# A change to a kernel

A Trainium2 kernel in raw Bass. Each change is traced through the code before it is run; then its result is given, and at the end why.

## The inputs

The reference program's inputs, by name, type and shape:

~~~text
x: float32 [128, 64, 256]
adj: int32 [128, 64, 64]
L0_gnn_W_proj: float32 [256, 256]
L0_gnn_W_att: float32 [8, 64]
L0_gnn_b_att: float32 [8]
L1_gnn_attn_w: float32 [3, 512]
L1_gnn_attn_b: float32 [3]
L1_gnn_W1: float32 [3, 256, 1024]
L1_gnn_b1: float32 [3, 1024]
L1_gnn_W2: float32 [3, 1024, 256]
L1_gnn_b2: float32 [3, 256]
L1_gnn_g1: float32 [3, 256]
L1_gnn_beta1: float32 [3, 256]
L1_gnn_g2: float32 [3, 256]
L1_gnn_beta2: float32 [3, 256]
~~~

## The kernel

This version passes the check below. Parts that the changes do not touch are left out, as marked.

~~~python
from contextlib import ExitStack
import concourse.bass as bass
from concourse import mybir
F32 = mybir.dt.float32
F32R = mybir.dt.float32r
I32 = mybir.dt.int32
ALU = mybir.AluOpType
ACT = mybir.ActivationFunctionType
AX = mybir.AxisListType.X
P = 128
NEG = -1e30
SLOPE = 0.2
EPS = 1e-5
def at_least(eng, sem, value):
    if not isinstance(value, int) or value > 0:
        eng.wait_ge(sem, value)
def pause(eng, sem, value, own):
    if not isinstance(value, int) or value > 0:
        eng.wait_ge(sem, value)
        eng.sem_inc(own, 1)
class Steps:
    def __init__(self, eng, sem, per):
        self.eng, self.sem, self.per, self.base, self.k = eng, sem, per, 0, 0
    def unit(self, n):
        assert self.k in (0, self.per), self.k
        self.base, self.k = n * self.per, 0
# ... lines 27 to 29 left out
    def done(self, instruction):
        self.k += 1
        instruction.then_inc(self.sem, 1)
    def wait(self):
        self.eng.wait_ge(self.sem, self.base + self.k)
def graph_net(nc, x, adj, w_proj, w_att, b_att, attn_w, attn_b, w1, b1, w2, b2, g1, beta1, g2, beta2, out):
    B, N, D = x.shape
    H, K2 = w_att.shape
    HK = K2 // 2
    L, _, F = w1.shape
    NT = B * N // P
    GPT = P // N
    KD = D // P
    CF = F // P
    TG = 4
    NG = NT // TG
    TOK = TG * P
    QG = 4
    LAPS = NG // QG
    SLOTS = L * QG
    WC = D + 2 * H
    HC = HK + 1
# ... lines 52 to 58 left out
    def row(ap, n):
        return ap.rearrange("(a n) -> a n", a=1).broadcast_to([P, n])
    ctx = ExitStack()
    with ctx:
        def sb(name, shape, dt=F32, where=None):
            return (where or ctx).enter_context(nc.sbuf_tensor(name, shape, dt))
        def sem(name):
            return ctx.enter_context(nc.semaphore(name))
        bank = [ctx.enter_context(nc.psum_tensor(f"bank{i}", [P, 512], F32)) for i in range(6)]
        heads2 = ctx.enter_context(nc.psum_tensor("bank6_7", [P, 2, 512], F32))
        bank += [heads2[:, 0, :], heads2[:, 1, :]]
        ident = sb("ident", [P, P])
        node_of = sb("node_of", [P, N])
        same_graph = sb("same_graph", [P, P])
        minus_half = sb("minus_half", [P, TG])
        w1_hi, w1_lo = (sb(n, [P, L, KD, F], F32R) for n in ("w1_hi", "w1_lo"))
# ... lines 75 to 80 stand in the diff
        XR = QG * TG
        xin = sb("xin", [P, XR, D])
        adjin = sb("adjin", [P, XR, N], I32)
        x_cur = xin[:].rearrange("p (g t) d -> p g t d", g=QG)
        adj_raw = adjin[:].rearrange("p (g t) j -> p g t j", g=QG)
# ... lines 86 to 89 left out
        raw = sb("raw_weights", [P, L, KD * F])
        raw_end = raw[:].rearrange("p l f -> p (l f)")
        TP = TG // 2
        def in_raw(at, *shape):
# ... lines 94 to 99 left out
        mask = in_raw(0, QG, TG * N).rearrange("p g (t j) -> p g t j", t=TG)
        x_other = in_raw(1024, 2, TP * D).rearrange("p g (t d) -> p g t d", t=TP)
        diag_hi, diag_lo = (sb(n, [P, TG, N], F32R) for n in ("diag_hi", "diag_lo"))
        mask_sum = in_raw(2048, TG, N)
        scored2, leaky2, shifted2 = (in_raw(at, TG, N) for at in (2560, 2816, 3072))
# ... lines 105 to 109 left out
        ve_a, ve_f, ng_a, ng_f = (sb(n, [P, TG]) for n in ("ve_a", "ve_f", "ng_a", "ng_f"))
        rs_a, rs_f, nm_a, nm_f = (sb(n, [P, TG]) for n in ("rs_a", "rs_f", "nm_a", "nm_f"))
        first = ExitStack()
        second = ExitStack()
# ... lines 114 to 120 stand in the diff
            s_w2, s_ready = sem("w2_loaded"), sem("w2_seen")
            s_col, s_rows, s_cat, s_batt = sem("columns_loaded"), sem("rows_loaded"), sem("wcat_loaded"), sem("batt_loaded")
            s_fill, s_const, s_same = sem("consts_filled"), sem("consts_made"), sem("same_graph_made")
            s_su = sem("wcat_steps")
            s_bias, s_b1, s_beta = sem("bias_products"), sem("bias_kept"), sem("beta_parts_made")
            s_whi, s_wlo, s_w2lo = sem("weight_hi"), sem("w1_lo_made"), sem("w2_lo_made")
            W1P, W2P = KD * F // 4, L * CF * D // (NT - 16)
            hrelu = sb("hrelu", [P, 2, D], where=first)
            hT = sb("hT", [P, 2, D], where=first)
            xh = sb("xh", [P, 4, H, HC], where=first)
            xh_other = sb("xh_other", [P, 4, HP, HC], where=first)
            src_hi, src_lo = (sb(n, [P, 4, H], F32R, where=first) for n in ("src_hi", "src_lo"))
            a_dst = sb("a_dst", [P, 4, H], where=first)
            dst_diag = sb("dst_diag", [P, 2, H, N], where=first)
            no_edge = sb("no_edge", [P, 2, N], F32R, where=first)
# ... lines 136 to 145 left out
            watt_row = scratch[:, 0:2 * D].rearrange("p (i h k) -> p i h k", i=2, h=H)
            prod = scratch[:, 2 * D:3 * D].rearrange("p (h k) -> p h k", h=H)
            stats = sb("stats", [P, 2, 6], where=first)
            mv = sb("mv", [P, 4, 2, 2], where=first)
            vare, neg, rstd, nmr = (sb(n, [P, 4, 2], where=first) for n in ("vare", "neg", "rstd", "nmr"))
# ... lines 151 to 156 left out
            q_xp, q_xh, q_asd, q_diag = sem("q_proj"), sem("q_xh"), sem("q_src_dst"), sem("q_diag")
            q_bc, q_d, q_e = sem("q_masked_spread"), sem("q_shifted"), sem("q_weights")
            q_cp, q_identr, q_xs, q_own_pe = sem("q_scores_kept"), sem("q_ident_r"), sem("q_xh_other"), sem("q_tensor_paused")
# ... lines 160 to 166 stand in the diff
                    step(tau, tau)
                with eng.Fori(HEAD // 4, NT // 4) as i:
                    for t in range(4):
                        step(i * 4 + t, t)
# ... lines 171 to 173 left out
            def has(T):
                return not isinstance(T, int) or 0 <= T < NT
            def w1_parts(tau):
                return W1_PARTS.get(tau, ()) if isinstance(tau, int) else ()
            def w1_part(w, part):
                return w[:, part // 4].rearrange("p c f -> p (c f)")[:, part % 4 * W1P:(part % 4 + 1) * W1P]
            def splits_w2(tau):
                return not isinstance(tau, int)
# ... lines 182 to 187 left out
            def first_sync(sp, tail):
# ... lines 189 to 198 left out
                with nc.allow_non_contiguous_dma(reason="small columns, broadcast rows"):
                    load_group(0, 0)
                    for k in range(KD):
                        sp.dma_start(wcat[:, k, 0:D], w_proj[k * P:(k + 1) * P, :]).then_inc(s_cat, 16)
                    for i in range(2):
                        sp.dma_start(watt_row[:, i], w_att[:, i * HK:(i + 1) * HK].rearrange("(a h) k -> a h k", a=1)
                                     .broadcast_to([P, H, HK])).then_inc(s_cat, 16)
# ... lines 206 to 218 stand in the diff
                    pause(sp, q_xs, 32 * T, q_own_sp)
                    sp.dma_start(xh_other[0:N, r % 4], xh[N:P, r % 4, 0:HP]).then_inc(q_xs, 16)
                    sp.dma_start(xh_other[N:P, r % 4], xh[0:N, r % 4, HP:H]).then_inc(q_xs, 16)
                def step(tau, t, m):
                    if has(tau - 4):
                        exchange(tau - 4, t - 4)
                    if t % 4 == 3 and (not isinstance(tau, int) or 4 <= m + 2 < NG):
                        pause(sp, q_res, (m - 1) * 4, q_own_sp)
                        load_group(m + 2, (t // 4 + 2) % 4)
                    if t % 4 == 1 and (not isinstance(tau, int) or 0 <= m - 3 < NG):
# ... lines 229 to 234 stand in the diff
                for tau in range(NT - 16, NT + LAG):
                    step(tau, tau, tau // 4)
                    tail(tau)
                for g in range((NT + LAG - 2) // 4 - 2, NG):
                    store_group(g, g % 2)
            def first_tensor(pe, tail):
                def step(tau, t):
                    T, r = tau - 8, (t - 8)
                    if has(T):
# ... lines 244 to 246 left out
                        for p in range(HP):
                            for e in range(2):
                                for g in range(GPT):
                                    rows = slice(e * N, (e + 1) * N)
                                    value = xh[rows, r % 4, e * HP + p, :] if e == g else xh_other[rows, r % 4, p, :]
                                    mm = pe.matmul(heads2[g * N:(g + 1) * N, e, p * P:p * P + HC],
                                                   weights_T[rows, r % 2, p, g * N:(g + 1) * N], value, start=True, stop=True)
                        mm.then_inc(q_ag, 1)
                    T, r = tau - 2, (t - 2)
                    if has(T):
# ... lines 257 to 260 left out
                        for k in range(KD):
                            mm = pe.transpose(bank[r % 2][:, k * P:(k + 1) * P], hrelu[:, r % 2, k * P:(k + 1) * P], ident[:])
                        mm.then_inc(q_tr, 1)
                    T, r = tau - 7, (t - 7)
                    if has(T):
                        pe.wait_ge(q_e, T + 1)
                        at_least(pe, q_ev, T)
                        for p in range(HP):
                            mm = pe.transpose(bank[5][:, p * P:(p + 1) * P], weights[:, p].rearrange("p e j -> p (e j)"), ident[:])
                        mm.then_inc(q_wt, 1)
# ... lines 271 to 286 left out
                    if has(T):
                        if isinstance(T, int) and T == 0:
                            pe.wait_ge(s_su, 2 * KD * 2)
# ... lines 290 to 292 left out
                        for k in range(KD):
                            mm = pe.matmul(bank[2 + r % 2][:, 0:WC], hT[:, r % 2, k * P:(k + 1) * P], wcat[:, k, :],
                                           start=(k == 0), stop=(k == KD - 1))
                        mm.then_inc(q_xp, 1)
                steps(pe, step, tail)
            def first_scalar(act, tail):
                def step(tau, t):
# ... lines 300 to 309 left out
                    if has(T):
# ... lines 311 to 315 left out
                        act.copy(xh[:, r % 4, :, 0:HK], bank[2 + r % 2][:, 0:D].rearrange("p (h k) -> p h k", h=H)).then_inc(q_xh, 1)
# ... lines 317 to 329 left out
                    if has(T):
                        act.wait_ge(q_nmr, T + 1)
                        at_least(act, q_tr, T - 1)
                        act.activation(hrelu[:, r % 2, :], xin[:, T % XR, :], ACT.Relu,
                                       bias=nmr[:, r % 4, 0:1], scale=rstd[:, r % 4, 0:1]).then_inc(q_h, 1)
# ... lines 335 to 346 left out
                    if has(T):
# ... lines 348 to 350 left out
                        act.activation(x_act[:, T % 8, :],
                                       x_res[:, T % 8, :], ACT.Relu,
                                       bias=nmr[:, (r + 1) % 4, 1:2], scale=rstd[:, (r + 1) % 4, 1:2]).then_inc(q_act, 1)
                    if isinstance(tau, int) and tau == HEAD - 1:
                        act.wait_ge(s_w2, 16 * L)
                        act.sem_inc(s_ready, 1)
                steps(act, step, tail)
            def first_gpsimd(pool, tail):
                pool.memset(ident[:], 0.0).then_inc(s_fill, 1)
                pool.memset(node_of[:], 0.0).then_inc(s_fill, 1)
# ... lines 361 to 370 left out
                def step(tau, t):
                    if splits_w2(tau):
                        pool.wait_ge(s_whi, 4 * L + 1 + (tau - HEAD))
                        pool.tensor_tensor(w2_part(w2_lo, tau), raw_part(tau),
                                           w2_part(w2_hi, tau).bitcast(F32), ALU.subtract).then_inc(s_w2lo, 1)
# ... lines 376 to 386 left out
                    if has(T):
# ... lines 388 to 390 left out
                        pool.tensor_tensor(x_res[:, T % 8, :], headout[:], xin[:, T % XR, :], ALU.add).then_inc(q_res, 1)
                    T, r = tau - 4, (t - 4)
                    if has(T):
                        pool.wait_ge(q_asd, 3 * T + 2)
                        at_least(pool, q_bc, T - 1)
                        for hs in (slice(0, H // 2), slice(H // 2, H)):
                            pool.tensor_tensor(dst_diag[:, r % 2, hs], node_of[:].unsqueeze(1).broadcast_to([P, H // 2, N]),
                                               a_dst[:, r % 4, hs].unsqueeze(2).broadcast_to([P, H // 2, N]),
                                               ALU.mult).then_inc(q_diag, 1)
                    if counted(tau):
                        pool.wait_ge(q_rs, tau + 1)
                        pool.tensor_tensor(nmr[:, t % 4, :], neg[:, t % 4, :], rstd[:, t % 4, :], ALU.mult).then_inc(q_nmr, 1)
                steps(pool, step, tail)
            def first_vector(dve, tail):
                dve.memset(same_graph[:], 0.0).then_inc(s_same, 1)
# ... lines 406 to 430 stand in the diff
                        dve.tensor_scalar(no_edge[:, r % 2], adjin[:, T % XR, :], 0.0, NEG, ALU.is_le, ALU.mult).then_inc(q_ne, 1)
                    if has(tau):
                        if t % 4 == 0:
                            pause(dve, q_ld, 32 * (tau // 4 + 1), q_own)
                        dve.bn_stats(stats[:, 0, :], xin[:, tau % XR, :]).then_inc(q_s0, 1)
                    if isinstance(tau, int) and tau == HEAD - 1:
                        dve.wait_ge(s_col, 48)
                        dve.tensor_copy(beta1_parts[:, :, :, 0], beta1_col[:]).then_inc(s_beta, 1)
                        dve.wait_ge(s_beta, 1)
                        dve.tensor_tensor(beta1_parts[:, :, :, 1], beta1_col[:], beta1_parts[:, :, :, 0].bitcast(F32),
                                          ALU.subtract).then_inc(s_beta, 1)
                    scores = tau - 6
                    if has(scores):
                        score.unit(scores)
                        dve.wait_ge(q_cp, scores + 1)
# ... lines 446 to 451 left out
                    if has(scores):
                        score.wait()
# ... lines 454 to 463 left out
                    if has(T):
                        dve.wait_ge(q_xh, T + 1)
                        at_least(dve, q_bc, T - 3)
                        dve.tensor_copy(src_hi[:, r % 4, :], bank[2 + r % 2][:, D:D + H]).then_inc(q_asd, 1)
# ... lines 468 to 473 left out
                    if counted(tau):
                        dve.wait_ge(q_mean, tau + 1)
                        dve.tensor_scalar(neg[:, t % 4].unsqueeze(2), mv[:, t % 4, :, 0:1], -1.0, None, ALU.mult)
                        dve.tensor_scalar(vare[:, t % 4].unsqueeze(2), mv[:, t % 4, :, 1:2], EPS, None, ALU.add).then_inc(q_mv, 1)
                    if has(scores):
                        score.wait()
# ... lines 480 to 483 left out
                    if has(T):
                        heads.wait()
# ... lines 486 to 490 left out
                    if has(T):
# ... lines 492 to 494 left out
                        X = bank[2 + r % 2]
                        dve.tensor_tensor(a_dst[:, r % 4, :], X[:, D + H:D + 2 * H], batt_row[:], ALU.add).then_inc(q_asd, 1)
# ... lines 497 to 505 left out
        with second:
            nT_hi, nT_lo = (sb(n, [P, 2, KD, TOK], F32R, where=second) for n in ("nT_hi", "nT_lo"))
# ... lines 508 to 512 left out
            HID, FF = (bank[0], bank[1], bank[4]), (bank[2], bank[3])
            SPREAD = ATT_T = bank[5]
            AGG = NT_B = (bank[6], bank[7])
            BEHIND = 2
            s_in = [sem(f"group_loaded{g}") for g in range(QG)]
# ... lines 518 to 526 left out
            s_spread, s_sc, s_sh, s_at = sem("dst_spread"), sem("score_steps"), sem("shifted_ready"), sem("attn_ready")
            s_atT, s_atk, s_agg = sem("attn_T_ready"), sem("attn_T_kept"), sem("aggregated")
            s_inv, s_u, s_sta, s_mva = sem("row_sums"), sem("residual_a"), sem("a_stats"), sem("a_mean_var")
            s_rsa, s_nma, s_n = sem("a_rstd"), sem("a_shift"), sem("n_ready")
            s_nT, s_nhi, s_nlo, s_base = sem("nT"), sem("nT_hi_ready"), sem("nT_lo_ready"), sem("base_ready")
            s_b, s_g2, s_c1 = sem("bias_rows_loaded"), sem("g2_rows_loaded"), sem("c1_row_made")
            b2_row = y_tok[:, 0, 0:L, :]
# ... lines 534 to 540 stand in the diff
            def first_part_over(eng):
                eng.wait_ge(q_act, NT)
                eng.wait_ge(q_nmr, NT + 9)
                eng.wait_ge(q_vh, 2 * NT)
                eng.wait_ge(q_ag, NT)
                eng.wait_ge(q_st, 32 * NG)
            def layer_group(s):
                return s % SLOTS // QG, s % QG
            def ahead(s, last):
                return [not last or s + n < SLOTS for n in (1, 2, 3)]
            def second_sync(sp):
                def load(lap, g):
                    n = lap * QG + g
                    sp.dma_start(x_cur[:, g], act_d[:, bass.ts(n, TG), :]).then_inc(s_in[g], 16)
                    sp.dma_start(adj_raw[:, g], adj_v[:, bass.ts(n, TG), :]).then_inc(s_in[g], 16)
# ... lines 556 to 558 left out
                def tail(tau):
                    g, at = divmod(tau - (NT - 3), 4)
# ... lines 561 to 563 left out
                    if tau == NT + 4:
                        sp.wait_ge(s_w2lo, NT - HEAD)
                        exchange(0, 0)
                        exchange(0, 1)
                def before():
                    first_part_over(sp)
                    with nc.allow_non_contiguous_dma(reason="broadcast rows"):
                        for dst, src, done in ((c1_row[:], beta1, s_b), (b2_row, b2, s_b),
                                               (g2_row[:], g2, s_g2), (beta2_row[:], beta2, s_g2)):
                            sp.dma_start(dst.rearrange("p l d -> p (l d)"),
                                         row(src.rearrange("l d -> (l d)"), L * D)).then_inc(done, 16)
# ... lines 575 to 588 left out
                def exchange(i, s):
                    l, g = layer_group(s)
                    V = i * SLOTS + s
# ... lines 592 to 599 left out
                def some(i, which, last):
                    for s in which:
                        nxt, nxt2, nxt3 = ahead(s, last)
# ... lines 603 to 614 left out
            def second_tensor(pe):
# ... lines 616 to 622 left out
                def turn_attn(V, s):
                    pe.wait_ge(s_at, V + 1)
                    for t in range(TP):
                        mm = pe.transpose(ATT_T[:, t * P:(t + 1) * P], attn[:, t].rearrange("p e j -> p (e j)"), ident[:])
                    mm.then_inc(s_atT, 1)
                def aggregate(V, s):
# ... lines 629 to 631 left out
                    for t in range(TP):
                        for e in range(2):
                            for g in range(GPT):
                                rows = slice(e * N, (e + 1) * N)
                                value = x_cur[rows, q, e * TP + t, :] if e == g else x_other[rows, s % 2, t, :]
                                mm = pe.matmul(AGG[e][g * N:(g + 1) * N, t * D:(t + 1) * D],
                                               attn_T[rows, t, g * N:(g + 1) * N], value, start=True, stop=True)
                    mm.then_inc(s_agg, 1)
                def turn_n(V, s):
                    for k in range(KD):
                        if k == 0:
                            pe.wait_ge(s_n, TG * (V + 1))
                        for t in range(TG):
                            mm = pe.transpose(NT_B[k][:, t * P:(t + 1) * P], n_tok[:, s % 2, t, k * P:(k + 1) * P], ident[:])
                        mm.then_inc(s_nT, 1)
                def hidden(U, s, c):
                    l, g = layer_group(s)
                    if c == 0:
                        pe.wait_ge(s_nlo, KD * (U + 1))
                    at_least(pe, s_split, CF * U + c - 2)
                    for k in range(KD):
                        for p, (w, a) in enumerate(((w1_hi, nT_hi), (w1_hi, nT_lo), (w1_lo, nT_hi))):
                            mm = pe.matmul(HID[(CF * s + c) % 3][:], w[:, l, k, c * P:(c + 1) * P], a[:, s % 2, k, :],
                                           start=(k == 0 and p == 0), stop=(k == KD - 1 and p == 2))
                    mm.then_inc(s_hid, 1)
                def output(U, s, c):
                    l, g = layer_group(s)
                    r = (CF * s + c) % HRING
                    pe.wait_ge(s_split, CF * U + c + 1)
                    if c == 0:
                        at_least(pe, s_y, TG * U)
                    for t in range(TG):
                        for p, (a, w) in enumerate(((hid_hi, w2_hi), (hid_hi, w2_lo), (hid_lo, w2_hi))):
                            mm = pe.matmul(FF[t // 2][:, (t % 2) * D:(t % 2 + 1) * D], a[:, r, t * P:(t + 1) * P],
# ... lines 666 to 703 stand in the diff
                    for done, count in ((q_hT, NT), (q_xh, NT), (q_asd, 3 * NT), (q_vs, 2 * NT), (q_cp, NT), (s_b1, 2)):
                        pe.wait_ge(done, count)
                def some(i, which, last):
                    for s in which:
                        U = i * SLOTS + s
                        nxt, nxt2, nxt3 = ahead(s, last)
                        for c in range(CF):
# ... lines 711 to 721 stand in the diff
                        for c in range(CF - BEHIND, CF):
                            output(U, s, c)
                first_tensor(pe, tail)
                slots(pe, before, some, lambda U: None)
            def second_scalar(act):
                def gelu(U, s, c):
                    l, g = layer_group(s)
                    h = HID[(CF * s + c) % 3]
                    act.wait_ge(s_hid, CF * U + c + 1)
                    act.activation(h[:], h[:], ACT.Gelu, bias=b1_col[:, l, c:c + 1]).then_inc(s_gelu, 1)
                def high(U, s, c):
                    act.wait_ge(s_gelu, CF * U + c + 1)
                    at_least(act, s_ff, CF * U + c + 1 - HRING)
                    act.copy(hid_hi[:, (CF * s + c) % HRING, :], HID[(CF * s + c) % 3][:]).then_inc(s_hi, 1)
# ... lines 736 to 740 left out
                def exp(V, s):
                    act.wait_ge(s_sh, V + 1)
                    at_least(act, s_atT, V)
                    act.activation(attn.rearrange("p t e j -> p e t j"),
                                   shifted2.rearrange("p (e t) j -> p e t j", e=2), ACT.Exp).then_inc(s_at, 1)
# ... lines 746 to 749 left out
                def norm_n(V, s):
                    act.wait_ge(s_nma, V + 1)
                    for t in range(TG):
                        act.activation(n_tok[:, s % 2, t, :], n_tok[:, s % 2, t, :], ACT.Identity, bias=nm_a[:, t:t + 1],
                                       scale=rs_a[:, t:t + 1]).then_inc(s_n, 1)
                def split_n(V, s):
                    l, g = layer_group(s)
                    for k in range(KD):
                        act.wait_ge(s_nT, KD * V + k + 1)
                        act.activation(nT_hi[:, s % 2, k, :], NT_B[k][:], ACT.Copy, scale=g1_col[:, l, k:k + 1]).then_inc(s_nhi, 1)
                def tail(tau):
                    if tau == NT + 7:
                        exp(0, 0)
                    if tau == NT + 8:
                        keep_attn(0, 0)
# ... lines 765 to 783 stand in the diff
                                norm_n(U + 1, s + 1)
                            if nxt and c == 5:
                                split_n(U + 1, s + 1)
                        if nxt2:
                            exp(U + 2, s + 2)
                def after(U):
                    norm_y(U, (SLOTS - 1) % 2, range(TG))
                first_scalar(act, tail)
                slots(act, before, some, after)
            def second_gpsimd(pool):
                pool.sem_inc(s_fin, 4)
                pool.sem_inc(s_x, 8)
                HALF = (slice(0, TG // 2), slice(TG // 2, TG))
                def post(i, s):
# ... lines 798 to 802 left out
                    for h in HALF:
                        pool.tensor_tensor(xg[:, h], y[:, h], g2_row[:, l].unsqueeze(1).broadcast_to([P, TG // 2, D]),
                                           ALU.mult).then_inc(s_x, 1)
                    for n, h in enumerate(HALF):
                        pool.wait_ge(s_x, 4 * U + 9 + n)
                        pool.tensor_tensor(xg[:, h], xg[:, h], beta2_row[:, l].unsqueeze(1).broadcast_to([P, TG // 2, D]),
                                           ALU.add).then_inc(s_x, 1)
                def finish(i, s):
                    l, g = layer_group(s)
                    U = i * SLOTS + s
                    if s % SLOTS // QG == L - 1:
                        pool.wait_ge(s_res[g % 2], 16 * (i * (QG // 2) + g // 2 + 1))
                        for n, h in enumerate(HALF):
                            pool.wait_ge(s_x, 4 * U + 11 + n)
                            pool.tensor_tensor(x_fin[:, g % 2, h], x_fin[:, g % 2, h], y_tok[:, s % 2, h],
                                               ALU.add).then_inc(s_fin, 1)
                def make_base(V, s):
                    l, g = layer_group(s)
                    pool.wait_ge(s_n, TG * (V + 1))
                    pool.wait_ge(s_nT, KD * (V + 1))
                    base = n_tok[:, s % 2]
                    for h in HALF:
                        pool.tensor_tensor(base[:, h], base[:, h], g1_row[:, l].unsqueeze(1).broadcast_to([P, TG // 2, D]),
                                           ALU.mult).then_inc(s_base, 1)
                    for n, h in enumerate(HALF):
                        pool.wait_ge(s_base, 4 * V + 1 + n)
                        pool.tensor_tensor(base[:, h], base[:, h], c1_row[:, l].unsqueeze(1).broadcast_to([P, TG // 2, D]),
                                           ALU.add).then_inc(s_base, 1)
                def scale_n(V):
# ... lines 832 to 835 left out
                    pool.tensor_tensor(nm_a[:], ng_a[:], rs_a[:], ALU.mult).then_inc(s_nma, 1)
                def scale_y(U):
# ... lines 838 to 840 left out
                    pool.wait_ge(s_rsf, U + 1)
                    pool.tensor_tensor(nm_f[:], ng_f[:], rs_f[:], ALU.mult).then_inc(s_nmf, 1)
                def before():
# ... lines 844 to 850 stand in the diff
                def some(i, which, last):
                    for s in which:
                        U = i * SLOTS + s
                        nxt, nxt2, nxt3 = ahead(s, last)
# ... lines 855 to 859 left out
                        if nxt:
# ... lines 861 to 870 left out
            def second_vector(dve):
                score = Steps(dve, s_sc, 9)
                def low(U, s, c):
                    r = (CF * s + c) % HRING
                    dve.wait_ge(s_hi, CF * U + c + 1)
                    dve.tensor_tensor(hid_lo[:, r, :], HID[(CF * s + c) % 3][:], hid_hi[:, r, :].bitcast(F32),
                                      ALU.subtract).then_inc(s_split, 1)
                def take_y(i, s):
                    U = i * SLOTS + s
                    dve.wait_ge(s_ff, CF * (U + 1))
                    dve.wait_ge(s_base, 4 * U + 4)
                    dve.wait_ge(s_x, 4 * U + 4)
                    if 0 <= s - 2 - (L - 1) * QG:
                        dve.wait_ge(s_fin, 2 * (i * QG + s + 1 - (L - 1) * QG))
                    elif s < 2:
                        dve.wait_ge(s_fin, 2 * (i * QG + s + 1))
                    for t in range(TG):
                        dve.tensor_tensor(y_tok[:, s % 2, t, :], FF[t // 2][:, (t % 2) * D:(t % 2 + 1) * D], n_tok[:, s % 2, t, :],
                                          ALU.add).then_inc(s_y, 1)
# ... lines 890 to 893 left out
                def spread_y(U):
# ... lines 895 to 899 left out
                    dve.tensor_scalar(ng_f[:].unsqueeze(2), mv_f[:, :, 0:1], -1.0, None, ALU.mult)
                    dve.tensor_scalar(ve_f[:].unsqueeze(2), mv_f[:, :, 1:2], EPS, None, ALU.add).then_inc(s_vef, 1)
                def dots_of(i, s, ts):
                    l, g = layer_group(s)
                    V = i * SLOTS + s
                    if ts[0] == 0:
                        if l == 0:
                            dve.wait_ge(s_in[g], 32 * (i + s // SLOTS + 1))
                        else:
                            dve.wait_ge(s_x, 4 * (V - QG) + 12)
                    for t in ts:
                        for j, dst in enumerate((s_src, s_dst)):
                            n = 2 * t + j
# ... lines 913 to 925 stand in the diff
                    dve.tensor_tensor(diag_hi[:], node_of[:].unsqueeze(1).broadcast_to([P, TG, N]),
                                      dst_hi[:].bitcast(F32).unsqueeze(2).broadcast_to([P, TG, N]), ALU.mult).then_inc(s_dg, 1)
# ... lines 928 to 942 stand in the diff
                    score.resume(V, 3)
                    score.wait()
                    dve.wait_ge(s_spread, V + 1)
                    for t in range(TG):
                        score.done(dve.scalar_tensor_tensor(scored2[:, t, :], SPREAD[:, t * N:(t + 1) * N], src_b[:, t:t + 1],
                                                            mask[:, g, t, :], ALU.add, ALU.add))
                    score.wait()
                    score.done(dve.scalar_tensor_tensor(leaky2, scored2, SLOPE, scored2, ALU.mult, ALU.max))
                    score.wait()
                    score.done(dve.tensor_reduce(top2[:], leaky2, AX, ALU.max))
                    score.wait()
                    at_least(dve, s_at, V)
                    dve.tensor_tensor(shifted2, leaky2, top2[:].unsqueeze(2).broadcast_to([P, TG, N]),
                                      ALU.subtract).then_inc(s_sh, 1)
                def row_sums(V):
                    dve.wait_ge(s_at, V + 1)
                    dve.tensor_reduce(row_sum[:].rearrange("p (e t) -> p e t", e=2), attn.rearrange("p t e j -> p e t j"),
                                      AX, ALU.add).then_inc(s_inv, 1)
# ... lines 961 to 963 left out
                def residual(i, s):
                    l, g = layer_group(s)
                    V = i * SLOTS + s
                    dve.wait_ge(s_agg, V + 1)
                    dve.wait_ge(s_inv, 2 * V + 2)
                    for t in range(TG):
                        dve.scalar_tensor_tensor(n_tok[:, s % 2, t, :], AGG[t // 2][:, (t % 2) * D:(t % 2 + 1) * D],
                                                 row_inv[:, t:t + 1], x_cur[:, g, t, :], ALU.mult, ALU.add).then_inc(s_u, 1)
# ... lines 972 to 975 left out
                def spread_n(V):
# ... lines 977 to 981 left out
                    dve.tensor_scalar(ng_a[:].unsqueeze(2), mv_a[:, :, 0:1], -1.0, None, ALU.mult)
                    dve.tensor_scalar(ve_a[:].unsqueeze(2), mv_a[:, :, 1:2], EPS, None, ALU.add).then_inc(s_vea, 1)
                def split_n(V, s):
                    l, g = layer_group(s)
                    for k in range(KD):
                        dve.wait_ge(s_nhi, KD * V + k + 1)
                        dve.scalar_tensor_tensor(nT_lo[:, s % 2, k, :], NT_B[k][:], g1_col[:, l, k:k + 1],
                                                 nT_hi[:, s % 2, k, :].bitcast(F32), ALU.mult, ALU.subtract).then_inc(s_nlo, 1)
# ... lines 990 to 997 stand in the diff
                        dots_of(0, 0, range(2, 4))
                        diagonal(0, 0)
# ... lines 1000 to 1005 stand in the diff
                        row_invs(0)
                        residual(0, 0)
                        stats_n(0, 0)
                        spread_n(0)
                    if tau == NT + 9:
# ... lines 1011 to 1016 stand in the diff
                    dve.wait_ge(s_b1, 1)
                    dve.tensor_tensor(b1_col[:], products[:, :, :, 1], b1_col[:], ALU.add).then_inc(s_b1, 1)
# ... lines 1019 to 1026 stand in the diff
                        nxt, nxt2, nxt3 = ahead(s, last)
                        if s > 0:
                            take_y(i, s - 1)
                        if nxt:
                            row_sums(U + 1)
                        if s > 0:
                            stats_y(U - 1, s - 1)
                        if nxt:
                            row_invs(U + 1)
                        if s > 0:
# ... lines 1037 to 1052 stand in the diff
                        low(U, s, 6)
                        if nxt3:
                            dots_of(i, s + 3, range(0, 2))
                        low(U, s, 7)
                        if nxt3:
                            dots_of(i, s + 3, range(2, 4))
                            diagonal(i, s + 3)
                def after(U):
                    take_y(LAPS - 1, SLOTS - 1)
                    stats_y(U, SLOTS - 1)
# ... lines 1063 to 1102 left out
~~~

## The check

Each version is built for the chip and then run in the instruction-level simulator with its race detector on. The run must end, and the outputs must be finite and agree with the reference within bounds. A version can fail by a data race, a semaphore race, a deadlock, NaN or inf, wrong values, a read of memory that it has not written, or a refusal by the build. The simulator fills memory that was never written with NaN and refuses most reads of bytes that still belong to an earlier tile.

## Change 1, to the kernel above

~~~diff
--- before.py
+++ after.py
@@ -75,6 +75,7 @@
         w2_hi, w2_lo = (sb(n, [P, L, CF, D], F32R) for n in ("w2_hi", "w2_lo"))
         b1_col = sb("b1_col", [P, L, CF])
         g1_col = sb("g1_col", [P, L, KD])
+        b1_raw = sb("b1_raw", [P, L, CF])
         g1_row = sb("g1_row", [P, L, D])
         att_row = sb("att_row", [P, L, 2, D])
         attb_row = sb("attb_row", [P, L])
@@ -114,7 +115,6 @@
         with first:
             wcat = sb("wcat", [P, KD, WC], where=first)
             batt_row = sb("batt_row", [P, H], where=first)
-            b1_raw = sb("b1_raw", [P, L, CF], where=first)
             beta1_col = sb("beta1_col", [P, L, KD], where=first)
             beta1_parts = sb("beta1_parts", [P, L, KD, 2], F32R, where=first)
             s_w1 = [sem(f"w1_loaded{l}") for l in range(L)]
@@ -160,7 +160,7 @@
             q_wt, q_ev, q_ag = sem("q_weights_T"), sem("q_weights_T_kept"), sem("q_heads")
             q_res, q_mean, q_act = sem("q_res"), sem("q_mean"), sem("q_act")
             HEAD, LAG = 16, 10
-            W1_PARTS = {5: (0, 1), 6: (2, 3), 7: (4, 5), 8: (6, 7), 9: (8,), 10: (9,), 11: (10,), 12: (11,)}
+            W1_PARTS = {6: (0, 1), 7: (2, 3), 8: (4, 5), 9: (6, 7), 10: (8, 9), 11: (10,), 12: (11,)}
             assert W2P * (NT - HEAD) == L * CF * D
             def steps(eng, step, tail):
                 for tau in range(HEAD):
@@ -206,13 +206,19 @@
                     sp.dma_start(batt_row[:], row(b_att, H)).then_inc(s_batt, 16)
                     for g in range(1, 4):
                         load_group(g, g)
-                    for col, src, n in ((beta1_col, beta1, KD), (g1_col, g1, KD), (b1_raw, b1, CF)):
-                        sp.dma_start(col[:], src.rearrange("l (c p) -> p l c", p=P)).then_inc(s_col, 16)
-                    sp.dma_start(g1_row[:].rearrange("p l d -> p (l d)"),
-                                 row(g1.rearrange("l d -> (l d)"), L * D)).then_inc(s_rows, 16)
-                    sp.dma_start(att_row[:].rearrange("p l a d -> p (l a d)"),
-                                 row(attn_w.rearrange("l d -> (l d)"), L * 2 * D)).then_inc(s_rows, 16)
-                    sp.dma_start(attb_row[:], row(attn_b, L)).then_inc(s_rows, 16)
+                def constants(tau):
+                    with nc.allow_non_contiguous_dma(reason="small columns, broadcast rows"):
+                        for at, col, src, n in ((6, beta1_col, beta1, KD), (7, g1_col, g1, KD), (8, b1_raw, b1, CF)):
+                            if tau == at:
+                                sp.dma_start(col[:], src.rearrange("l (c p) -> p l c", p=P)).then_inc(s_col, 16)
+                        if tau == 9:
+                            sp.dma_start(g1_row[:].rearrange("p l d -> p (l d)"),
+                                         row(g1.rearrange("l d -> (l d)"), L * D)).then_inc(s_rows, 16)
+                        if tau == 10:
+                            sp.dma_start(att_row[:].rearrange("p l a d -> p (l a d)"),
+                                         row(attn_w.rearrange("l d -> (l d)"), L * 2 * D)).then_inc(s_rows, 16)
+                        if tau == 12:
+                            sp.dma_start(attb_row[:], row(attn_b, L)).then_inc(s_rows, 16)
                 def exchange(T, r):
                     pause(sp, q_xh, T + 1, q_own_sp)
                     pause(sp, q_ag, T - 3, q_own_sp)
@@ -229,6 +235,7 @@
                         store_group(m - 3, (t // 4 - 3) % 2)
                 for tau in range(16):
                     step(tau, tau, tau // 4)
+                    constants(tau)
                 with sp.Fori(1, NT // 16 - 1) as i:
                     for t in range(16):
                         step(i * 16 + t, t, i * 4 + t // 4)
@@ -406,25 +413,28 @@
                 dve.wait_ge(s_same, 1)
                 for g in range(GPT):
                     dve.memset(same_graph[g * N:(g + 1) * N, g * N:(g + 1) * N], 1.0).then_inc(s_same, 1)
-                dve.wait_ge(s_cat, 16 * (KD + 2))
-                done = 0
-                for k in range(KD):
-                    for i in range(2):
-                        if done:
-                            dve.wait_ge(s_su, done)
-                        dve.tensor_tensor(prod[:], wcat[:, k, 0:D].rearrange("p (h k) -> p h k", h=H), watt_row[:, i],
-                                          ALU.mult).then_inc(s_su, 1)
-                        dve.wait_ge(s_su, done + 1)
-                        dve.tensor_reduce(wcat[:, k, D + i * H:D + (i + 1) * H], prod[:], AX, ALU.add).then_inc(s_su, 1)
-                        done += 2
                 dve.memset(xh[:, :, :, HK:HC], 1.0).then_inc(q_zero, 1)
                 dve.memset(mv[:], 0.0).then_inc(q_zero, 1)
                 dve.wait_ge(q_zero, 2)
                 dve.wait_ge(s_const, 3)
                 dve.tensor_copy(ident_r[:], ident[:]).then_inc(q_identr, 1)
+                def att_columns():
+                    dve.wait_ge(s_cat, 16 * (KD + 2))
+                    done = 0
+                    for k in range(KD):
+                        for i in range(2):
+                            if done:
+                                dve.wait_ge(s_su, done)
+                            dve.tensor_tensor(prod[:], wcat[:, k, 0:D].rearrange("p (h k) -> p h k", h=H), watt_row[:, i],
+                                              ALU.mult).then_inc(s_su, 1)
+                            dve.wait_ge(s_su, done + 1)
+                            dve.tensor_reduce(wcat[:, k, D + i * H:D + (i + 1) * H], prod[:], AX, ALU.add).then_inc(s_su, 1)
+                            done += 2
                 score = Steps(dve, q_vs, 2)
                 heads = Steps(dve, q_vh, 2)
                 def step(tau, t):
+                    if isinstance(tau, int) and tau == 2:
+                        att_columns()
                     T, r = tau - 4, (t - 4)
                     if has(T):
                         at_least(dve, q_bc, T - 1)
@@ -534,7 +544,7 @@
             def slots(eng, before, some, after):
                 before()
                 some(0, range(2), False)
-                with eng.Fori(0, LAPS - 1) as i:
+                for i in range(LAPS - 1):
                     some(i, range(2, SLOTS + 2), False)
                 some(LAPS - 1, range(2, SLOTS), True)
                 after((LAPS - 1) * SLOTS + SLOTS - 1)
@@ -666,38 +676,40 @@
                                            w[:, l, c, :], start=(c == 0 and t % 2 == 0 and p == 0),
                                            stop=(c == CF - 1 and p == 2), skip_group_check=True)
                     mm.then_inc(s_ff, 1)
-                def bias(l):
+                def bias(l, cs):
                     if l == 0:
                         pe.wait_ge(q_hT, NT)
                         pe.wait_ge(s_beta, 2)
                         pe.wait_ge(s_whi, 4 * L)
                         pe.wait_ge(s_wlo, 4 * L)
-                    for c in range(CF):
+                    for c in cs:
                         at = 2 * (l * CF + c)
                         for k in range(KD):
                             for w in (w1_hi, w1_lo):
                                 mm = pe.matmul(bank[0][:, at:at + 2], w[:, l, k, c * P:(c + 1) * P], beta1_parts[:, l, k, :],
                                                start=(c == 0 and k == 0 and w is w1_hi and l == 0),
                                                stop=(k == KD - 1 and w is w1_lo), skip_group_check=True)
-                    mm.then_inc(s_bias, 1)
+                    if cs[-1] == CF - 1:
+                        mm.then_inc(s_bias, 1)
                 def tail(tau):
                     if tau == NT + 5:
-                        bias(0)
-                    if tau == NT + 7:
-                        bias(1)
-                        bias(2)
+                        bias(0, range(CF))
                     if tau == NT + 6:
                         pe.wait_ge(s_samer, 1)
                         pe.wait_ge(q_ev, NT)
                         spread(0, 0)
+                        bias(1, range(CF // 2))
+                    if tau == NT + 7:
+                        bias(1, range(CF // 2, CF))
                     if tau == NT + 8:
                         turn_attn(0, 0)
                     if tau == NT + 9:
                         pe.wait_ge(q_vh, 2 * NT)
                         aggregate(0, 0)
+                        bias(2, range(CF))
                 def before():
+                    turn_n(0, 0)
                     spread(1, 1)
-                    turn_n(0, 0)
                     pe.wait_ge(s_whi, 4 * L + NT - HEAD)
                     pe.wait_ge(s_wlo, 4 * L)
                     pe.wait_ge(s_w2lo, NT - HEAD)
@@ -711,11 +723,11 @@
                             hidden(U, s, c)
                             if c >= BEHIND:
                                 output(U, s, c - BEHIND)
-                            if nxt and c == 0:
+                            if nxt and c == (1 if U == 0 else 0):
                                 turn_attn(U + 1, s + 1)
-                            if nxt and c == 1:
+                            if nxt and c == (2 if U == 0 else 1):
                                 aggregate(U + 1, s + 1)
-                            if nxt2 and c == 2:
+                            if nxt2 and c == (5 if U == 0 else 2):
                                 spread(U + 2, s + 2)
                             if nxt and c == 5:
                                 turn_n(U + 1, s + 1)
@@ -765,19 +777,20 @@
                 def before():
                     norm_n(0, 0)
                     act.wait_ge(s_col, 48)
-                    act.wait_ge(s_b1, 2)
                     first_part_over(act)
                     split_n(0, 0)
-                    exp(1, 1)
+                    act.wait_ge(s_b1, 2)
                 def some(i, which, last):
                     for s in which:
                         U = i * SLOTS + s
                         nxt, nxt2, nxt3 = ahead(s, last)
                         for c in range(CF):
                             gelu(U, s, c)
-                            if nxt and c == 0:
+                            if nxt and c == (1 if U == 0 else 0):
                                 keep_attn(U + 1, s + 1)
                             high(U, s, c)
+                            if U == 0 and c == 0:
+                                exp(1, 1)
                             if s > 0 and c in (2, 3):
                                 norm_y(U - 1, (s - 1) % 2, range(2 * c - 4, 2 * c - 2))
                             if nxt and c == 4:
@@ -844,7 +857,6 @@
                     scale_n(0)
                     pool.wait_ge(s_rows, 16 * 3)
                     pool.wait_ge(s_b, 32)
-                    pool.wait_ge(s_sh, 2)
                     pool.tensor_tensor(c1_row[:], c1_row[:], b2_row, ALU.add).then_inc(s_c1, 1)
                     pool.wait_ge(s_c1, 1)
                     pool.wait_ge(s_g2, 32)
@@ -913,13 +925,26 @@
                             at_least(dve, s_dots, 8 * V + n)
                             dve.tensor_tensor_reduce(dots, x_cur[:, g, t, :], att_row[:, l, j, :], 1.0, 0.0,
                                                      ALU.mult, ALU.add, dst[:, t:t + 1]).then_inc(s_dots, 1)
+                def make_mask(i, s):
+                    l, g = layer_group(s)
+                    V = i * SLOTS + s
+                    score.unit(V)
+                    if l == 0:
+                        dve.wait_ge(s_in[g], 32 * (i + s // SLOTS + 1))
+                        score.done(dve.tensor_tensor(mask_sum, adj_raw[:, g], node_of[:].unsqueeze(1).broadcast_to([P, TG, N]),
+                                                     ALU.add))
+                        score.wait()
+                        score.done(dve.tensor_scalar(mask[:, g], mask_sum, 0.0, NEG, ALU.is_le, ALU.mult))
+                        score.wait()
+                    else:
+                        score.k += 2
+                        dve.sem_inc(s_sc, 2)
                 def diagonal(i, s):
                     l, g = layer_group(s)
                     V = i * SLOTS + s
                     dve.wait_ge(s_dots, 2 * TG * (V + 1))
                     at_least(dve, s_spread, V)
                     dve.tensor_copy(dst_hi[:], s_dst[:]).then_inc(s_dhi, 1)
-                    score.unit(V)
                     score.done(dve.tensor_scalar(src_b[:], s_src[:], attb_row[:, l:l + 1], None, ALU.add))
                     dve.wait_ge(s_dhi, 2 * V + 1)
                     dve.tensor_tensor(dst_lo[:], s_dst[:], dst_hi[:].bitcast(F32), ALU.subtract).then_inc(s_dhi, 1)
@@ -928,15 +953,6 @@
                     dve.wait_ge(s_dhi, 2 * V + 2)
                     dve.tensor_tensor(diag_lo[:], node_of[:].unsqueeze(1).broadcast_to([P, TG, N]),
                                       dst_lo[:].unsqueeze(2).broadcast_to([P, TG, N]), ALU.mult).then_inc(s_dg, 1)
-                    if l == 0:
-                        score.done(dve.tensor_tensor(mask_sum, adj_raw[:, g], node_of[:].unsqueeze(1).broadcast_to([P, TG, N]),
-                                                     ALU.add))
-                        score.wait()
-                        score.done(dve.tensor_scalar(mask[:, g], mask_sum, 0.0, NEG, ALU.is_le, ALU.mult))
-                        score.wait()
-                    else:
-                        score.k += 2
-                        dve.sem_inc(s_sc, 2)
                 def scores(i, s):
                     l, g = layer_group(s)
                     V = i * SLOTS + s
@@ -990,8 +1006,10 @@
                 def tail(tau):
                     if tau == NT:
                         dve.tensor_copy(same_graph_r[:], same_graph[:]).then_inc(s_samer, 1)
+                    if tau == NT + 3:
+                        dve.wait_ge(s_w2lo, NT - HEAD)
+                        make_mask(0, 0)
                     if tau == NT + 4:
-                        dve.wait_ge(s_w2lo, NT - HEAD)
                         dve.wait_ge(s_rows, 16 * 3)
                         dots_of(0, 0, range(0, 2))
                     if tau == NT + 5:
@@ -1000,6 +1018,7 @@
                     if tau == NT + 6:
                         scores(0, 0)
                     if tau == NT + 7:
+                        make_mask(0, 1)
                         dots_of(0, 1, range(0, 2))
                     if tau == NT + 8:
                         row_sums(0)
@@ -1011,6 +1030,7 @@
                         dots_of(0, 1, range(2, 4))
                         diagonal(0, 1)
                 def before():
+                    dots_of(0, 2, range(0, 2))
                     dve.wait_ge(s_bias, L)
                     products = bank[0][:, 0:2 * L * CF].rearrange("p (l c e) -> p l c e", l=L, e=2)
                     dve.tensor_tensor(b1_col[:], products[:, :, :, 0], b1_raw[:], ALU.add).then_inc(s_b1, 1)
@@ -1019,8 +1039,6 @@
                     first_part_over(dve)
                     split_n(0, 0)
                     scores(0, 1)
-                    dots_of(0, 2, range(TG))
-                    diagonal(0, 2)
                 def some(i, which, last):
                     for s in which:
                         U = i * SLOTS + s
@@ -1037,16 +1055,26 @@
                             spread_y(U - 1)
                         low(U, s, 0)
                         low(U, s, 1)
+                        if U == 0:
+                            make_mask(0, 2)
                         if nxt:
                             residual(i, s + 1)
                             stats_n(U + 1, s + 1)
                         low(U, s, 2)
                         if nxt:
                             spread_n(U + 1)
+                        if U == 0:
+                            dots_of(0, 2, range(2, 4))
                         low(U, s, 3)
-                        if nxt2:
+                        if U == 0:
+                            diagonal(0, 2)
+                        elif nxt2:
                             scores(i, s + 2)
                         low(U, s, 4)
+                        if U == 0:
+                            scores(0, 2)
+                        if nxt3:
+                            make_mask(i, s + 3)
                         low(U, s, 5)
                         if nxt:
                             split_n(U + 1, s + 1)
~~~

### Trace

1. Inventory, in diff order.
- `b1_raw` moves from `first` to permanent.
- `W1_PARTS` shifts to taus 6 to 12.
- SP: column and row loads move into `constants(tau)`, taus 6 to 12 (`s_col`, `s_rows`).
- DVE: the wcat products become `att_columns()` at tau 2 (`s_su`, `prod`, `watt_row`).
- `slots`: the `Fori` over laps becomes a Python loop.
- PE: `bias(l, cs)` is split over tails NT+5, +6, +7, +9 (bank 0, `s_bias`); `turn_n(0,0)` goes ahead of `spread(1,1)`; U=0 placements change.
- ACT: `split_n(0,0)` precedes the `s_b1` wait; `exp(1,1)` follows `high(0)`.
- Pool: the wait `s_sh` 2 goes.
- DVE: `make_mask` is split from `diagonal`; tail, `before` and U=0 are reordered.

2. `b1_raw`. Its 3·8·4 = 96 bytes become permanent, so nothing of `second` overlays it. DVE reads it in `before`. The writer is the load at tau 8, and DVE waits `s_col` 48 at tau 15. Closed. Growth is small.

3. `W1_PARTS`. Taus 6 to 12 list 0..11 once each, 12 parts = 4·L with L=3, so `s_whi` 4·L still holds. The code that consumes the parts and reloads `raw` is left out.

4. `constants`. `s_col` gets three increments of 16 and `s_rows` three (9, 10, 12); the waits are for the full 48. Printed first readers are tau 15 for beta1 and NT+4 for the rows. SP at tau 12 waits on projections and heads of earlier T and on its own earlier exchanges, none of which need these columns. Closed.

5. `att_columns` at tau 2. Does anything before it need wcat's extra columns? PE waits `s_su` 2·KD·2 = 8 before projection T=0, and DVE steps 0 and 1 do only loads and statistics in the printed lines, so there is no cycle. `prod` is rewritten only after `wait_ge(s_su, done)`. `watt_row` and `prod` are views of `scratch`, whose definition is left out; printed score work starts at tau 6. Nothing printed touches it earlier.

6. Python laps. i, U and V become ints; `at_least` handles ints, and `U == 0` is a real test. For the middle laps s = 2..13, U = 12i+s, never 0 again. `layer_group(16)` wraps. Closed.

7. `bias`. Bank 0 has one start, at l=0, c=0, k=0, `w1_hi`. Does the split let another start clear bits in bank 0? The first-part transposes end at tau NT+1 and `q_hT` NT is waited; `spread`, `turn_attn` and `aggregate` use banks 5 to 7. The later groups use disjoint columns with clear bits: overwrite, then add, as the Trainium skill's PSUM page gives it. `cs[-1] == CF-1` is false for range(4) and true for (4..7), (0..7): `s_bias` reaches 3 = L. `hidden(0,0,0)` restarts bank 0 only after `s_nlo` 2, which DVE gives after both `b1_col` instructions.

8. ACT no longer waits `s_b1` before writing `nT_hi`. That buffer overlays the start of `first`: wcat 2176 bytes, batt_row 32, beta1_col 24, then the 48 bytes of `beta1_parts`, inside the 8192 bytes of `nT_hi` if both stacks start alike. PE reads `beta1_parts` in `bias(2)` at tail NT+9. Is that ordered? `split_n` has `act.wait_ge(s_nT, KD * V + k + 1)`, and `turn_n(0,0)` follows `bias(2)` in PE's program; the tensor-engine page of the Trainium skill says matmuls complete in program order. `s_nT` therefore covers the bias reads. DVE's `nT_lo` waits `s_nhi`, behind that. GELU still follows `s_b1` 2.

9. SP's row loads in `second` wait `first_part_over`, which does not cover bias. By the sizes above `beta1_parts` sits under `nT_hi`, not under those rows. The exact stack start depends on the allocator; the first 8192 bytes leave ample margin.

10. Pool without `s_sh` 2. The sum reads `c1_row` and `b2_row`, both covered by `s_b` 32, and `s_c1` orders the follow-up. No score buffer is touched.

11. `score` counts, 9 per unit. `make_mask(0,0)`: base 0, k=2. `diagonal` → 3. `scores` resumes at 3 and adds 4+1+1 → 9. `make_mask(0,1)` at NT+7 follows `scores(0,0)`, k=9, so the assert holds. `scores(0,1)` ends at 18. U=0: `make_mask(0,2)` → 20, `diagonal` 21, `scores(0,2)` 27, `make_mask(0,3)` → 29, `diagonal` 30; U=1 scores 3. For l>0, `sem_inc(s_sc, 2)` comes after `score.wait()` saw base+9, so it cannot mix with pending increments.

12. Mask bytes. At s=9, `make_mask` of 12 overwrites mask[0], last read by scores of slot 8; scores 11 has finished. At NT+3 the overlay on `raw` is guarded by `wait_ge(s_w2lo, NT - HEAD)`, moved along with it. `s_in[0]` is loaded around SP tau NT-3. For later laps the wait on `s_in` moves from after low 6 to after low 4; SP's load conditions are left out, but x_cur group 0 is last needed by slot 8, a slot earlier.

13. `dots_of(0,2, 0:2)` in `before` overwrites `s_src`/`s_dst` after `diagonal(0,1)`. Could the src_b read be outstanding? It is issued before `dst_lo`, whose completion `s_dhi` 2V+2 is waited before `diag_lo`; on the strict-FIFO Vector queue src_b has gone first. `s_dots` 16 is met. Later `dots_of(0,2, 2:4)` continues at n=4.

14. U=0 liveness. DVE `row_sums(1)` waits `s_at` 2: hidden 0 → gelu 0 → high 0 → exp(1), whose `s_sh` 2 came from `scores(0,1)` in `before`, fed by `spread(1,1)`. PE: hidden 1, `turn_attn(1)`; ACT: gelu 1, `keep_attn(1)`, high 1. PE: hidden 2, output 0 (low 0 follows `row_sums`/`row_invs`), aggregate(1); then residual. At c=5: hidden 5 needs low 2, output 3 needs low 3, and spread(2) needs `diagonal(0,2)`, directly after low 3. `scores(0,2)` waits `s_spread` 3 after low 4 (hidden 4 already issued). exp(2) follows c=7, and ACT's gelu 5 needs only hidden 5. No cycle.

15. Bank 5. `turn_attn(1)` waits `s_at` 2, past DVE's read of spread 1. spread(2) follows `aggregate(1)`, so `keep_attn(1)` has read; `diagonal(0,2)` waits `s_spread` 2, satisfied in `before`.

16. Weighing. No fault is found in printed lines. The riskiest new access is ACT's `nT_hi` write ahead of `s_b1`, closed by the `s_nT` wait behind `bias(2)` on PE. Residual risk lies in the left-out definition of `scratch` and SP's load waits. The forecast is a pass.

Verdict before the run: it passes the check (chance of passing: 80 in 100).

### Result

The version passed the check. It also gave the right result on a Trainium2 chip.

## Why change 1 passed

A near version failed with a data race:

~~~text
RaceCondition: Single-core race (core 0)
WRITE(nT_hi) without proper synchronization with prior op READ(b1_raw) which is DVE instruction #1085, but this WRITE is only synchronized with DVE instructions through #1063.
Prior Instruction I-18018 : DVE TensorTensor wait:S[bias_products]>=3 out=[dt.float32@b1_col_set:[[24, 128], [1, 24]]] in=[dt.float32@bank0_set:[[512, 128], [2, 24]], dt.float32@b1_raw_set:[[24, 128], [1, 24]]] op=AluOpType.add  update:S[bias_kept]++1
[cut]
~~~

From that version to this one:

~~~diff
--- before.py
+++ after.py
@@ -76,4 +76,5 @@
         b1_col = sb("b1_col", [P, L, CF])
         g1_col = sb("g1_col", [P, L, KD])
+        b1_raw = sb("b1_raw", [P, L, CF])
         g1_row = sb("g1_row", [P, L, D])
         att_row = sb("att_row", [P, L, 2, D])
@@ -115,5 +116,4 @@
             wcat = sb("wcat", [P, KD, WC], where=first)
             batt_row = sb("batt_row", [P, H], where=first)
-            b1_raw = sb("b1_raw", [P, L, CF], where=first)
             beta1_col = sb("beta1_col", [P, L, KD], where=first)
             beta1_parts = sb("beta1_parts", [P, L, KD, 2], F32R, where=first)
~~~

The easiest place to break is Scalar's new order in `before()`. `split_n(0, 0)` now writes `nT_hi` before `act.wait_ge(s_b1, 2)`, while Vector's `dve.tensor_tensor(b1_col[:], products[:, :, :, 0], b1_raw[:], ALU.add)` waits only for `s_bias`. The writes wait for `s_nT`, and that count stands for Tensor's work, not for this Vector read. `first_part_over` does not count the read either.

In the near version `b1_raw` was opened with `where=first`, and buffers of `second` reuse those bytes. Its message names exactly this pair: WRITE(nT_hi) against READ(b1_raw), DVE instruction #1085, with the write ordered only through #1063. The near version differs from this one only in where `b1_raw` is allocated. The line `b1_raw = sb("b1_raw", [P, L, CF])` makes it permanent, so `nT_hi` no longer shares its bytes and no wait is needed.

The neighbour `beta1_parts` stays in `first`. Its last readers are the matmuls of `bias(2, range(CF))`. `turn_n(0, 0)` follows them on Tensor, and `act.wait_ge(s_nT, KD * V + k + 1)` waits for it. The Trainium skill's tensor-engine page says matmuls complete in program order.

The rule that a write must be ordered after another engine's earlier read of the same bytes comes from the message.

The trace in hindsight. The forecast was right. Step 2 decided it: `b1_raw` "become permanent, so nothing of `second` overlays it". Step 8 found the early write and ordered it against the `beta1_parts` readers.

Step 16 gives half of the reason where it says the `nT_hi` write ahead of `s_b1` is "closed by the `s_nT` wait". That wait covers Tensor's bias reads, not Vector's read of `b1_raw`. Against Vector's read of `b1_raw` the new allocation of step 2 closes it, as the near run shows.

Step 12 is loose in "a slot earlier": slot 8 is one slot before s=9, but its residual already runs at s=7, two turns before, so the margin is larger.

Steps 3, 5 and 12 leaned on left-out lines, and step 9 on an assumed layout. The pass settles these doubts for the simulator. The chip run shows a right result.

To carry over. When a write into reused scratch is moved ahead of a wait, list every engine's and every DMA's last read and last write of each old buffer under those bytes. Each needs to be ordered before the write, or storage that is not reused.
